# A change to a kernel

A Trainium2 kernel in raw Bass. Each change is traced through the code before it is run; then its result is given, and at the end why.

## The inputs

The reference program's inputs, by name, type and shape:

~~~text
L0_attn_hidden_states: float32 [2, 1024, 512]
L0_attn_Wq: float32 [512, 1024]
L0_attn_Wk: float32 [512, 1024]
L0_attn_Wv: float32 [512, 2048]
L0_attn_Wg: float32 [512, 2048]
L0_attn_Ws: float32 [512, 1024]
L0_attn_Wo: float32 [2048, 512]
L0_attn_g_norm_weight: float32 [128]
L0_ffn_w_router: float32 [2, 512]
L0_ffn_w_fc: float32 [2, 2048, 512]
L0_ffn_w_proj: float32 [2, 512, 2048]
~~~

## The kernel

This version passes the check below. Parts that the changes do not touch are left out, as marked.

~~~python
from contextlib import ExitStack
import concourse.bass as bass
from concourse import mybir
F32 = mybir.dt.float32
F32R = mybir.dt.float32r
I32 = mybir.dt.int32
ALU = mybir.AluOpType
ACT = mybir.ActivationFunctionType
AX = mybir.AxisListType
P = 128
BATCH, SEQ, D = 2, 1024, 512
TOK = BATCH * SEQ
TILES = TOK // P
KC = D // P
EPS = 1e-5
EXPERTS, HIDDEN = 2, 2048
# ... lines 17 to 25 stand in the diff
GATHERS = 6
AHEAD = 2
assert HT % RING == 0 and HT == TILES and TILES == RT * GT
# ... lines 29 to 31 left out
UNIT = 512
UC = UNIT // CHUNK
UNITS = TOK // UNIT
HALVES = SEQ // UNIT
# ... lines 36 to 40 left out
PIECES = [(0, QKS // 2), (QKS // 2, QKS // 2), (QKS, PIECE), (QKS + PIECE, PIECE), (QKS + VG, WO)]
def phase_constants(nc, top):
# ... lines 43 to 49 left out
    const_done = top.enter_context(nc.semaphore("const_done"))
# ... lines 51 to 67 left out
def choose(dve, step, r, at, is1_done):
    dve.tensor_scalar(r["is1"][:, at], r["gap"][:, at], 0.0, None, ALU.is_lt).then_inc(is1_done, 1)
    step(dve.scalar_tensor_tensor(out=r["base"][:, at], in0=r["gap"][:, at], scalar=0.0, in1=r["rest"][:, at], op0=ALU.is_lt, op1=ALU.mult))
    step(dve.tensor_tensor(r["base"][:, at], r["base"][:, at], r["tok"][:, at], ALU.add))
def place(dve, step, r, at, later, total, rank_mm, n, rows_ready):
    dve.wait_ge(rank_mm, n)
    step(dve.tensor_tensor_scan(out=r["cum"][:, at], data0=total, data1=r["zero"][:, at],
                                initial=r["cum"][:, at.start - 1:at.start] if at.start else 0.0, op0=ALU.add, op1=ALU.add))
# ... lines 76 to 81 stand in the diff
        sb = lambda n, s, d=F32: ctx.enter_context(nc.sbuf_tensor(tag + n, s, d))
        sem = lambda n: top.enter_context(nc.semaphore(tag + n))
        wdiff = norms["wdiff"]
# ... lines 85 to 101 stand in the diff
            r_loaded, var_ready, rstd_done, shift_done = sem("rt_r_loaded"), sem("rt_var_ready"), sem("rt_rstd_done"), sem("rt_shift_done")
        xn_done = sem("rt_xn_done")
        mag_done = sem("rt_mag_done")
        em_done = sem("rt_em_done")
# ... lines 106 to 112 stand in the diff
        w_hi = sb("ff_w_hi", [P, RING, 2 * D], F32R)
        w_lo = sb("ff_w_lo", [P, RING, 2 * D], F32R)
        xg = sb("ff_xg", [P, GT, D])
        xT_hi = sb("ff_xT_hi", [P, KC, GROUP], F32R)
        xT_lo = sb("ff_xT_lo", [P, KC, GROUP], F32R)
        square = sb("ff_square", [P, 2, GROUP])
        factor = sb("ff_factor", [P, 2, GROUP])
        a = sb("ff_a", [P, 2, GROUP])
        a_hi = sb("ff_a_hi", [P, RING, GROUP], F32R)
# ... lines 122 to 131 stand in the diff
        w_lo_done = sem("ff_w_lo_done")
        x_turned = sem("ff_x_turned")
        x_hi_done = sem("ff_x_hi_done")
        x_lo_done = sem("ff_x_lo_done")
        up_done = sem("ff_up_done")
        square_done = sem("ff_square_done")
        factor_done = sem("ff_factor_done")
        a_done = sem("ff_a_done")
        a_hi_done = sem("ff_a_hi_done")
        a_lo_done = sem("ff_a_lo_done")
        down_done = sem("ff_down_done")
        y_act = sem("ff_y_act")
        y_dve = sem("ff_y_dve")
        y_stored = sem("ff_y_stored")
        y_free = sem("ff_y_free")
        if y_out is not None:
            marks = sb("rt_marks", [P, TILES, 2])
# ... lines 149 to 152 left out
            marks_ready, marked, late_loaded, late_known = sem("rt_marks_ready"), sem("rt_marked"), sem("ff_late_loaded"), sem("ff_late_known")
            added, stored = sem("ff_added"), sem("ff_stored")
# ... lines 155 to 179 stand in the diff
            def load_w(tile0, t):
                sp.dma_start(stage[:, t % RING, :], wff[bass.ds(tile0 + t % HT, 1), :, :].rearrange("a p n -> (a p) n")).then_inc(w_loaded[t % RING], 16)
            sp.wait_ge(table_ready, 1)
# ... lines 183 to 203 stand in the diff
                            sp.dma_start(late[:, :, :], sorted_marks[bass.ds(row, BLOCK), :].rearrange("(i p) c -> p i c", p=P)).then_inc(late_loaded, 16)
                    if takes_piece(j, t):
                        piece = t // piece_step - 1
                        col, width_p = PIECES[piece]
                        if piece > 0:
# ... lines 209 to 216 stand in the diff
                for i in range(TILES):
                    sp.wait_ge(added, i + 1)
                    sp.dma_start(y_out[i * P:(i + 1) * P, :], xres[:, i, :]).then_inc(stored, 16)
                sp.wait_ge(stored, 16 * TILES)
        @block.gpsimd
# ... lines 222 to 228 stand in the diff
                pool.wait_ge(rstd_done, g + 1)
                pool.tensor_tensor(shift[:, tiles(g)], nmean[:, tiles(g)], rstd[:, tiles(g)], ALU.mult).then_inc(shift_done, 1)
            def scatter(g):
# ... lines 232 to 244 stand in the diff
                for i in range(TILES):
# ... lines 246 to 252 stand in the diff
                    pool.indirect_dma_start(out=ring[i % GATHERS], out_offset=None, in_=slot_rows,
                                            in_offset=bass.IndirectOffsetOnAxis(ap=gather_row[:, i:i + 1], axis=0)).then_inc(loaded[i % GATHERS], 16)
                pool.wait_ge(late_known, 1)
                pool.wait_ge(stored, 16 * TILES)
                for i in range(BLOCK // P):
                    pool.indirect_dma_start(out=y[:, i, :], out_offset=None, in_=y_out,
                                            in_offset=bass.IndirectOffsetOnAxis(ap=late_i[:, i:i + 1], axis=0)).then_inc(back_loaded, 16)
# ... lines 260 to 264 left out
            def slot_body(j, width, after):
                if y_out is not None and not after:
                    finish()
                    return
                for t in range(HT):
                    if takes_piece(j, t):
                        piece = t // piece_step
                        col, width_p = PIECES[piece]
# ... lines 273 to 298 stand in the diff
                act.activation(w_hi[:, t % RING, :], stage[:, t % RING, :], ACT.Copy).then_inc(w_hi_done, 1)
# ... lines 300 to 306 stand in the diff
            act.wait_ge(down_done, RING)
            for t in range(AHEAD):
                split_w(0, t)
# ... lines 310 to 338 stand in the diff
        @block.vector
        def _(dve):
            n = [0]
            def step(ins):
                n[0] += 1
                ins.then_inc(dve_step, 1)
                dve.wait_ge(dve_step, n[0])
            def statistics(g):
                dve.wait_ge(in_loaded[g], 16)
                for i in range(g * RT, (g + 1) * RT):
                    last = dve.bn_stats(stats[:, i, :], xres[:, i, :])
                step(last)
                for i in range(g * RT, (g + 1) * RT):
                    last = dve.bn_aggr(mv[:, i, :], stats[:, i, :])
# ... lines 353 to 417 stand in the diff
                                  ALU.subtract).then_inc(w_lo_done, 1)
            def split_x(j, width, k0, k1):
# ... lines 420 to 423 left out
            dve.sem_inc(w_lo_done, RING)
            dve.sem_inc(y_dve, 1)
            dve.sem_inc(factor_done, 2)
# ... lines 427 to 433 stand in the diff
                                         in1=xres[:, i, :], op0=ALU.mult, op1=ALU.add).then_inc(added, 1)
            def slot_body(j, width, after):
                finishes = y_out is not None and not after
                if finishes:
# ... lines 438 to 463 stand in the diff
                    dve.wait_ge(down_done, j * HT + HT + RING)
                    for i in range(BLOCK // P):
                        dve.scalar_tensor_tensor(out=y[:, i, :], in0=ps_y[i][:, :], scalar=late[:, i, 1:2], in1=y[:, i, :],
                                                 op0=ALU.mult, op1=ALU.add).then_inc(back_added, 1)
# ... lines 468 to 487 stand in the diff
                    last.then_inc(x_turned, 1)
# ... lines 489 to 494 stand in the diff
                    pe.wait_ge(square_done, j * HT + t + 1)
                    pe.wait_ge(factor_done, j * HT + t + 1)
                    parts = ((w_lo, xT_hi), (w_hi, xT_lo), (w_hi, xT_hi))
                    for k in range(KC):
                        if t == 0:
                            pe.wait_ge(x_lo_done, j * KC + k + 1)
                        for n, (w, x) in enumerate(parts):
                            last = pe.matmul(ps_h[t % 2][:, 0:width], w[:, r, k * P:(k + 1) * P], x[:, k, 0:width],
                                             start=(k == 0 and n == 0), stop=(k == KC - 1 and n == 2))
                    last.then_inc(up_done, 1)
                def down(t):
# ... lines 506 to 523 stand in the diff
                        turn_x(j + 1, after, 2, KC)
                    down(t)
# ... lines 526 to 532 stand in the diff
        xT_hi = sb("at_xT_hi", [P, KC, TOK], F32R)
        xT_lo = sb("at_xT_lo", [P, KC, TOK], F32R)
        stage, w_hi, w_lo = aw["stage"], aw["hi"], aw["lo"]
# ... lines 536 to 573 left out
        rt_step, is1_done, rank_mm, rows_ready, scattered = (
            sem("at_rt_step"), sem("at_is1_done"), sem("at_rank_mm"), sem("at_rows_ready"), sem("at_scattered"))
# ... lines 576 to 581 left out
        tiles = lambda m: slice(m * UC, (m + 1) * UC)
# ... lines 583 to 642 left out
                def norm(k):
                    for h in range(2):
                        cols = slice(h * UC, (h + 1) * UC)
                        pool.wait_ge(ms_done, count(i, k, 2, h + 1))
                        pool.tensor_tensor(coef[:, cols], ms[:, cols], c["minus_half"][:, cols], ALU.pow).then_inc(coef_done, 1)
# ... lines 648 to 759 left out
        def _(dve):
# ... lines 761 to 765 left out
            def step(ins):
                n_steps[0] += 1
                ins.then_inc(rt_step, 1)
                dve.wait_ge(rt_step, n_steps[0])
# ... lines 770 to 843 left out
            def pair(i, last_pair):
                for k in range(UNITS):
# ... lines 846 to 913 left out
                            last = dve.tensor_tensor_reduce(out=rt_spare[t % UC], in0=rt_xn[t % UC], in1=norms["wdiff"][:], scale=1.0, scalar=0.0,
                                                            op0=ALU.mult, op1=ALU.add, accum_out=routing["gap"][:, t:t + 1])
# ... lines 916 to 925 left out
                    for b in range(2):
                        for cc, h in ((2 * b, 0), (2 * b, 1), (2 * b + 1, 0), (2 * b + 1, 1)):
                            last = dve.scalar_tensor_tensor(out=u[:, h, cc, :], in0=R[h][:, cc * P:(cc + 1) * P], scalar=coef[:, 4 * h + cc:4 * h + cc + 1],
                                                            in1=gate[:, k % 2, cc, h * DV:(h + 1) * DV], op0=ALU.mult, op1=ALU.mult)
# ... lines 930 to 935 stand in the diff
                        dve.wait_ge(u_hi, count(i, k, 2, b + 1))
                        dve.tensor_tensor(uT_lo[:, b, :, :].rearrange("p h t -> p (h t)"), R[2 + b][:, :],
                                          uT_hi[:, b, :, :].rearrange("p h t -> p (h t)").bitcast(F32), ALU.subtract).then_inc(u_lo, 1)
# ... lines 939 to 1125 left out
def macaron(nc, x, wff, router, watt, gnorm, out):
    sorted_rows = nc.dram_tensor("sorted_rows", [TOK, D], F32, kind="Internal").ap()
    sorted_marks = nc.dram_tensor("sorted_marks", [TOK, 2], F32, kind="Internal").ap()
    slot_rows = nc.dram_tensor("slot_rows", [TOK + BLOCK, D], F32, kind="Internal").ap()
    with ExitStack() as top:
        sb = lambda n, s, d=F32: top.enter_context(nc.sbuf_tensor(n, s, d))
        c = phase_constants(nc, top)
        xres = sb("xres", [P, TILES, D])
        norms = {"mv": sb("mv", [P, TILES, 2])}
        for n in ("vare", "nmean", "rstd", "shift"):
            norms[n] = sb(n, [P, TILES])
# ... lines 1137 to 1143 stand in the diff
            aw[n] = top.enter_context(nc.semaphore("at_" + n))
        loaded = [top.enter_context(nc.semaphore(f"loaded{n}")) for n in range(GATHERS)]
        half_weight = sb("half_weight", [P, TILES])
        gather_row = sb("gather_row", [P, TILES], I32)
        slot_table = sb("slot_table", [P, 2, 8], I32)
        def feed_forward(tag, x_in, *to_out):
# ... lines 1150 to 1156 stand in the diff
    import concourse.bacc as bacc
# ... lines 1158 to 1181 left out
~~~

## The check

Each version is built for the chip and then run in the instruction-level simulator with its race detector on. The run must end, and the outputs must be finite and agree with the reference within bounds. A version can fail by a data race, a semaphore race, a deadlock, NaN or inf, wrong values, a read of memory that it has not written, or a refusal by the build. The simulator fills memory that was never written with NaN and refuses most reads of bytes that still belong to an earlier tile. The race detector takes semaphore waits and drains, with what follows from them, as order. Queue order serves between TensorE's matmuls and transposes, except in the row-tile case below; on another engine it does not order a compute instruction's write after an earlier compute instruction's read, whatever the distance. It also counts as data races, when nothing orders them, two engines on one PSUM bank and 32-partition quadrant, reads included; two matmuls from different row tiles of one tiling mode into one bank and quadrant; and two Pool instructions in which different Q7 cores both read or both write the same 16 partitions, the cores being counted from each operand's start partition. A wait on an engine's compute instruction covers its earlier compute instructions. Most reads of SBUF or PSUM bytes last written under another tensor's name are refused, padding included.

## Change 1, to the kernel above

~~~diff
--- before.py
+++ after.py
@@ -17,9 +17,11 @@
 HT = HIDDEN // P
 GROUP = 512
 GROUPS = TOK // GROUP
-SLOTS = GROUPS + 1
-BLOCK = GROUP // 2
-BLOCKS = TOK // BLOCK
+WIDTHS = (GROUP, GROUP, GROUP, GROUP // 2, GROUP // 2, P)
+SLOTS = len(WIDTHS)
+EDGE = SLOTS - 1
+BLOCK = P
+BLOCKS = 2 * GROUP // BLOCK
 GT = GROUP // P
 RT = 4
 RING = 4
@@ -76,6 +78,19 @@
     step(dve.tensor_tensor(r["behind"][:, at], later, r["cum"][:, at], ALU.subtract))
     dve.tensor_tensor(r["row_i"][:, at], r["base"][:, at], r["behind"][:, at], ALU.add).then_inc(rows_ready, 1)
     step(dve.tensor_tensor(r["pos"][:, at], r["base"][:, at], r["behind"][:, at], ALU.add))
+def early_slot(dve, step, r, slot_table, n, ready):
+    back, want, seen = r["back"], r["want"], r["cum"][:, (n + 2) * RT - 1:(n + 2) * RT]
+    if n == 0:
+        step(dve.tensor_scalar(back[:, 0:1], seen, float(GROUP), None, ALU.is_gt))
+        dve.tensor_scalar(slot_table[:, 1, 0:1], back[:, 0:1], float(TOK - GROUP), None, ALU.mult)
+    else:
+        step(dve.tensor_scalar(want[:, 0:1], back[:, 0:1], float(GROUP), float(GROUP), ALU.mult, ALU.add))
+        step(dve.tensor_tensor(back[:, 1:2], seen, want[:, 0:1], ALU.is_gt))
+        step(dve.tensor_scalar(want[:, 1:2], back[:, 0:1], -float(GROUP), float(GROUP), ALU.mult, ALU.add))
+        dve.scalar_tensor_tensor(out=slot_table[:, 1, 1:2], in0=back[:, 1:2], scalar=float(2 * GROUP), in1=want[:, 1:2], op0=ALU.mult, op1=ALU.add)
+    last = dve.tensor_scalar(slot_table[:, 0, n:n + 1], back[:, n:n + 1], float(HT), None, ALU.mult)
+    if ready is not None:
+        last.then_inc(ready, 1)
 def phase_feed_forward(nc, top, tag, c, x_in, router, wff, watt, xres, norms, r, aw, half_weight, gather_row, slot_table, sorted_rows, slot_rows,
                        loaded=None, sorted_marks=None, y_out=None):
     with ExitStack() as ctx:
@@ -85,17 +100,22 @@
         rows = sb("rt_router", [P, EXPERTS, D]) if x_in is not None else None
         stats = sb("rt_stats", [P, TILES, 6])
         mv, vare, nmean, rstd, shift = (norms[n] for n in ("mv", "vare", "nmean", "rstd", "shift"))
-        gap, is1, cum, zero, tok, rest, behind, pos, row_i, slot = (r[n] for n in (
-            "gap", "is1", "cum", "zero", "tok", "rest", "behind", "pos", "row_i", "slot"))
+        gap, is1, cum, zero, tok, rest, behind, pos, row_i, edges = (r[n] for n in (
+            "gap", "is1", "cum", "zero", "tok", "rest", "behind", "pos", "row_i", "edges"))
         mag = sb("rt_mag", [P, TILES])
         em = sb("rt_em", [P, TILES])
         if x_in is not None:
             tok_i = sb("rt_tok_i", [P, TILES], I32)
-            slot_i = sb("rt_slot_i", [P, BLOCKS], I32)
+            edges_i = sb("rt_edges_i", [P, BLOCKS], I32)
+            late_x = sb("rt_late_x", [P, 2, D])
+        else:
+            junk = sb("rt_junk", [P, 2, D])
         blocks = sb("rt_blocks", [P, BLOCKS])
+        rest_rows = sb("rt_rest_rows", [P, 2])
         border = sb("rt_border", [P, 6])
+        reach = sb("rt_reach", [P, 2])
         inside = sb("rt_inside", [P, TILES])
-        table = sb("rt_table", [P, 2, 8])
+        table = sb("rt_table", [P, 2, SLOTS])
         in_loaded = [sem(f"rt_in_loaded{i}") for i in range(TILES // RT)] if x_in is not None else []
         if x_in is not None:
             iota_done = sem("rt_iota")
@@ -106,7 +126,7 @@
         is1_done = sem("rt_is1_done")
         rank_mm = sem("rt_rank_mm")
         rows_ready = sem("rt_rows_ready")
-        scattered = sem("rt_scattered")
+        scattered = {g: sem(f"rt_scattered{g}") for g in range(0 if x_in is not None else TILES // RT - 1, TILES // RT)}
         table_ready = sem("rt_table_ready")
         dve_step = sem("rt_dve_step")
         stage = sb("ff_stage", [P, RING, 2 * D])
@@ -122,10 +142,12 @@
         a_lo = sb("ff_a_lo", [P, RING, GROUP], F32R)
         y = sb("ff_y", [P, GT, D])
         xn_rest = sb("ff_xn_rest", [P, TILES - 2 * GT - 2, D])
+        xe = xg[:, GT - 1, :].rearrange("p (k t) -> p k t", k=KC)
         ps_y = [ctx.enter_context(nc.psum_tensor(f"{tag}ff_ps_y{t}", [P, D], F32)) for t in range(GT)]
         ps_h = [ctx.enter_context(nc.psum_tensor(f"{tag}ff_ps_h{t}", [P, GROUP], F32)) for t in range(2)]
         ps_x = [ctx.enter_context(nc.psum_tensor(f"{tag}ff_ps_x{t}", [P, GROUP], F32)) for t in range(2)]
-        ps_later, ps_total = [b[:, 0:RT] for b in ps_y], [b[:, RT:2 * RT] for b in ps_y]
+        rank_bank = [ps_y[0], ps_y[1], ps_x[0], ps_x[1]]
+        ps_later, ps_total = [b[:, 0:RT] for b in rank_bank], [b[:, RT:2 * RT] for b in rank_bank]
         w_loaded = [sem(f"ff_w_loaded{r}") for r in range(RING)]
         x_loaded = sem("ff_x_loaded")
         w_hi_done = sem("ff_w_hi_done")
@@ -155,25 +177,26 @@
             back_loaded, back_added, back_stored = sem("ff_back_loaded"), sem("ff_back_added"), sem("ff_back_stored")
         block = ctx.enter_context(nc.Block())
         steps = range(0 if x_in is not None else TILES // RT - 1, TILES // RT)
-        tiles_here = len(steps) * RT
+        at_once = [g for g in steps if g < 2]
+        with_slot = [g for g in steps if g >= 2]
+        KNOWN = 3
+        y_copied = [sum(max(w // P // 2, 1) for w in WIDTHS[:j]) for j in range(SLOTS + 1)]
         tiles = lambda g: slice(g * RT, (g + 1) * RT)
         piece_step = HT // (len(PIECES) - 1)
-        takes_piece = lambda j, t: x_in is not None and isinstance(j, int) and j == GROUPS - 1 and t % piece_step == 0
+        takes_piece = lambda j, t: x_in is not None and j == EDGE - 3 and t % piece_step == 0
         def normed(i):
-            for room in (xg, y, a):
-                if i < room.shape[1]:
-                    return room[:, i, :]
-                i -= room.shape[1]
-            return xn_rest[:, i, :]
+            if i < 2 * GT:
+                return (xg, y)[i // GT][:, i % GT, :]
+            return late_x[:, i - 2 * GT, :] if i < 2 * GT + 2 else xn_rest[:, i - 2 * GT - 2, :]
+        def edge_a(t):
+            return a[:, t % 2, (t // 2 % 2) * P:(t // 2 % 2 + 1) * P]
         def all_slots(engine, slot_body):
-            with engine.Fori(0, GROUPS - 1) as j:
-                slot_body(j, GROUP, GROUP)
-            slot_body(GROUPS - 1, GROUP, BLOCK)
-            slot_body(GROUPS, BLOCK, 0)
+            for j in range(SLOTS):
+                slot_body(j, WIDTHS[j], WIDTHS[j + 1] if j < EDGE else 0)
         @block.sync
         def _(sp):
             if x_in is not None:
-                for g in steps:
+                for g in range(TILES // RT):
                     sp.dma_start(xres[:, tiles(g), :], x_in.rearrange("(i p) d -> p i d", p=P)[:, tiles(g), :]).then_inc(in_loaded[g], 16)
                     if g == 0:
                         sp.dma_start(rows[:, :, :], router.rearrange("e d -> (e d)").partition_broadcast(P).rearrange("p (e d) -> p e d", e=EXPERTS)).then_inc(r_loaded, 16)
@@ -183,21 +206,29 @@
             first = sp.value_load(slot_table[0:1, 0, 0:1], min_val=0, max_val=HT)
             for t in range(AHEAD):
                 load_w(first, t)
-            sp.wait_ge(scattered, 16 * tiles_here)
-            sp.dma_start(xg[:, :, :], sorted_rows[0:GROUP, :].rearrange("(i p) d -> p i d", p=P)).then_inc(x_loaded, 16)
+            row0 = sp.value_load(slot_table[0:1, 1, 0:1], min_val=0, max_val=TOK - GROUP)
+            for g in at_once:
+                sp.wait_ge(scattered[g], 16 * RT)
+            sp.dma_start(xg[:, :, :], sorted_rows[bass.ds(row0, GROUP), :].rearrange("(i p) d -> p i d", p=P)).then_inc(x_loaded, 16)
             for t in range(AHEAD, RING):
                 load_w(first, t)
             def slot_body(j, width, after):
-                tile0 = sp.value_load(slot_table[0:1, 0, bass.ds(j, 1)], min_val=0, max_val=HT)
-                if after:
-                    tile0_next = sp.value_load(slot_table[0:1, 0, bass.ds(j + 1, 1)], min_val=0, max_val=HT)
+                first_slot = j == 0
+                tile0 = sp.value_load(slot_table[0:1, 0, j:j + 1], min_val=0, max_val=HT)
+                if after and not first_slot:
+                    sp.wait_ge(table_ready, KNOWN)
+                    tile0_next = sp.value_load(slot_table[0:1, 0, j + 1:j + 2], min_val=0, max_val=HT)
                 for t in range(RING, HT + RING):
                     if after and t == 2 * RING:
                         sp.wait_ge(x_turned, j * KC + KC)
-                        if after == GROUP:
-                            row = (j + 1) * GROUP
+                        if first_slot:
+                            sp.wait_ge(table_ready, 2)
+                            tile0_next = sp.value_load(slot_table[0:1, 0, 1:2], min_val=0, max_val=HT)
+                            if x_in is not None:
+                                sp.wait_ge(scattered[2], 16 * RT)
                         else:
-                            row = sp.value_load(slot_table[0:1, 1, GROUPS:SLOTS], min_val=0, max_val=TOK - BLOCK)
+                            sp.wait_ge(scattered[3], 16 * RT)
+                        row = sp.value_load(slot_table[0:1, 1, j + 1:j + 2], min_val=0, max_val=TOK - after)
                         sp.dma_start(xg[:, 0:after // P, :], sorted_rows[bass.ds(row, after), :].rearrange("(i p) d -> p i d", p=P)).then_inc(x_loaded, 16)
                         if y_out is not None and after == BLOCK:
                             sp.wait_ge(marked, 16 * TILES)
@@ -209,8 +240,11 @@
                             sp.wait_ge(aw["piece_lo"], piece + 1)
                         sp.dma_start(aw["stage"][:, 0:width_p], watt[0, :, col:col + width_p]).then_inc(aw["piece_loaded"], 16)
                     if after or t < HT:
-                        sp.wait_ge(w_hi_done, j * HT + t + 1)
-                        sp.wait_ge(w_lo_done, j * HT + t + 1)
+                        if j < EDGE:
+                            sp.wait_ge(w_hi_done, j * HT + t + 1)
+                            sp.wait_ge(w_lo_done, j * HT + t + 1)
+                        else:
+                            sp.wait_ge(down_done, j * HT + t + 1)
                         load_w(tile0 if t < HT else tile0_next, t)
             all_slots(sp, slot_body)
             if y_out is not None:
@@ -222,7 +256,7 @@
         def _(pool):
             if x_in is not None:
                 pool.iota(tok_i[:], pattern=[[P, TILES]], base=0, channel_multiplier=1).then_inc(iota_done, 1)
-                pool.iota(slot_i[:], pattern=[[1, BLOCKS]], base=0, channel_multiplier=0).then_inc(iota_done, 1)
+                pool.iota(edges_i[:], pattern=[[P, BLOCKS]], base=P, channel_multiplier=0).then_inc(iota_done, 1)
             def norm(g):
                 pool.wait_ge(var_ready, g + 1)
                 pool.tensor_tensor(rstd[:, tiles(g)], vare[:, tiles(g)], c["minus_half"][:, tiles(g)], ALU.pow).then_inc(rstd_done, 1)
@@ -232,13 +266,15 @@
                 pool.wait_ge(rows_ready, g - steps[0] + 1)
                 for i in range(g * RT, (g + 1) * RT):
                     pool.indirect_dma_start(out=sorted_rows, out_offset=bass.IndirectOffsetOnAxis(ap=row_i[:, i:i + 1], axis=0),
-                                            in_=normed(i), in_offset=None).then_inc(scattered, 16)
+                                            in_=normed(i), in_offset=None).then_inc(scattered[g], 16)
+            for g in at_once:
+                norm(g)
+            for g in at_once:
+                scatter(g)
             if x_in is not None:
-                norm(0)
-                norm(1)
-            for g in steps:
-                if x_in is not None and g + 2 in steps:
-                    norm(g + 2)
+                for g in with_slot:
+                    norm(g)
+            for g in with_slot:
                 scatter(g)
             if y_out is not None:
                 pool.wait_ge(marks_ready, 1)
@@ -246,7 +282,7 @@
                     pool.indirect_dma_start(out=sorted_marks, out_offset=bass.IndirectOffsetOnAxis(ap=row_i[:, i:i + 1], axis=0),
                                             in_=marks[:, i, :], in_offset=None).then_inc(marked, 16)
             def finish():
-                pool.wait_ge(scattered, 16 * tiles_here)
+                pool.wait_ge(scattered[3], 16 * RT)
                 for i in range(TILES):
                     if i >= GATHERS:
                         pool.wait_ge(added, i - GATHERS + 1)
@@ -273,26 +309,40 @@
                         pool.wait_ge(aw["piece_hi"], piece + 1)
                         pool.tensor_tensor(aw["lo"][:, col:col + width_p], aw["stage"][:, 0:width_p],
                                            aw["hi"][:, col:col + width_p].bitcast(F32), ALU.subtract).then_inc(aw["piece_lo"], 1)
-                pool.wait_ge(y_act, j * 2 + width // P // 2 + 1)
-                pool.wait_ge(y_dve, j * 2 + width // P // 2 + 1)
-                pool.dma_start(slot_rows[bass.ds(j * GROUP, width), :].rearrange("(i p) d -> p i d", p=P), y[:, 0:width // P, :]).then_inc(y_stored, 16)
+                pool.wait_ge(y_act, y_copied[j + 1] + 1)
+                pool.wait_ge(y_dve, y_copied[j + 1] + 1)
+                if after:
+                    pool.wait_ge(table_ready, 1 if j == 0 else KNOWN)
+                    to = pool.value_load(slot_table[0:1, 1, j:j + 1], min_val=0, max_val=TOK - width)
+                else:
+                    to = TOK
+                pool.dma_start(slot_rows[bass.ds(to, width), :].rearrange("(i p) d -> p i d", p=P), y[:, 0:width // P, :]).then_inc(y_stored, 16)
                 pool.wait_ge(y_stored, j * 16 + 16)
                 pool.sem_inc(y_free, 1)
             pool.sem_inc(y_free, 1)
             if x_in is not None:
                 pool.sem_inc(aw["piece_lo"], 1)
             all_slots(pool, slot_body)
-            pool.wait_ge(scattered, 16 * tiles_here)
+            for g in steps:
+                pool.wait_ge(scattered[g], 16 * RT)
         @block.scalar
         def _(act):
-            for g in steps:
+            def norm_rows(g):
                 if x_in is not None:
                     act.wait_ge(shift_done, g + 1)
                 for i in range(g * RT, (g + 1) * RT):
                     act.activation(normed(i), xres[:, i, :], ACT.Identity, bias=shift[:, i:i + 1],
                                    scale=rstd[:, i:i + 1]).then_inc(xn_done, 1)
-            act.wait_ge(mag_done, 1)
-            act.activation(em[:], mag[:], ACT.Exp, scale=-1.0).then_inc(em_done, 1)
+            def beside(t):
+                if t == 0 and 2 in with_slot:
+                    norm_rows(2)
+                if t == 2:
+                    norm_rows(3)
+                if t == 12:
+                    act.wait_ge(mag_done, 1)
+                    act.activation(em[:], mag[:], ACT.Exp, scale=-1.0).then_inc(em_done, 1)
+            for g in at_once:
+                norm_rows(g)
             def split_w(j, t):
                 act.wait_ge(w_loaded[t % RING], (j * (HT // RING) + t // RING + 1) * 16)
                 act.wait_ge(down_done, j * HT + t + 1)
@@ -300,7 +350,7 @@
             def split_x(j, width, k0, k1):
                 for k in range(k0, k1):
                     act.wait_ge(x_turned, j * KC + k + 1)
-                    act.activation(xT_hi[:, k, 0:width], ps_x[k % 2][:, 0:width], ACT.Copy).then_inc(x_hi_done, 1)
+                    act.activation(xT_hi[:, k, 0:width] if j < EDGE else xe[:, k, :], ps_x[k % 2][:, 0:width], ACT.Copy).then_inc(x_hi_done, 1)
             act.sem_inc(w_hi_done, RING)
             act.sem_inc(y_act, 1)
             act.sem_inc(square_done, 2)
@@ -310,29 +360,38 @@
             split_x(0, GROUP, 0, KC)
             def slot_body(j, width, after):
                 for t in range(HT):
-                    if t == 0:
+                    if t == 0 and j < EDGE:
                         split_w(j, AHEAD)
                     act.wait_ge(up_done, j * HT + t + 1)
+                    if j == EDGE and t >= 2:
+                        act.wait_ge(a_done, j * HT + t - 1)
                     act.activation(square[:, t % 2, 0:width], ps_h[t % 2][:, 0:width], ACT.Square).then_inc(square_done, 1)
+                    if j == EDGE:
+                        continue
                     if 0 < t < HT - AHEAD:
                         split_w(j, t + AHEAD)
                     if after and t == HT - 1:
                         split_x(j + 1, after, 0, 2)
                     act.wait_ge(a_done, j * HT + t + 1)
                     act.activation(a_hi[:, t % RING, 0:width], a[:, t % 2, 0:width], ACT.Copy).then_inc(a_hi_done, 1)
-                    if after and t + AHEAD >= HT:
+                    if j + 1 < EDGE and t + AHEAD >= HT:
                         split_w(j, t + AHEAD)
                     if takes_piece(j, t - piece_step // 2):
                         piece = t // piece_step
                         col, width_p = PIECES[piece]
                         act.wait_ge(aw["piece_loaded"], (piece + 1) * 16)
                         act.activation(aw["hi"][:, col:col + width_p], aw["stage"][:, 0:width_p], ACT.Copy).then_inc(aw["piece_hi"], 1)
+                    if j == 0:
+                        beside(t)
                 if after:
                     split_x(j + 1, after, 2, KC)
                 elif y_out is not None:
                     return
                 act.wait_ge(y_free, j + 1)
                 act.wait_ge(down_done, j * HT + HT + RING)
+                if j == EDGE:
+                    act.activation(y[:, 0, 0:D // 2], ps_y[0][:, 0:D // 2], ACT.Copy).then_inc(y_act, 1)
+                    return
                 for i in range(0, width // P, 2):
                     act.activation(y[:, i, :], ps_y[i][:, :], ACT.Copy).then_inc(y_act, 1)
             all_slots(act, slot_body)
@@ -353,65 +412,96 @@
                 step(last)
                 dve.tensor_scalar(nmean[:, tiles(g)], mv[:, tiles(g), 0], -1.0, None, ALU.mult)
                 dve.tensor_scalar(vare[:, tiles(g)], mv[:, tiles(g), 1], EPS, None, ALU.add).then_inc(var_ready, 1)
-            def covered(g):
-                return x_in is not None and g + 2 in steps
-            def route(g):
-                for i in range(g * RT, (g + 1) * RT):
-                    if i == g * RT + RT // 2 and g - 1 in steps and not covered(g - 1):
-                        place_step(g - 1)
+            def gaps(g, tiles_of):
+                for i in tiles_of:
                     dve.wait_ge(xn_done, i - steps[0] * RT + 1)
-                    last = dve.tensor_tensor_reduce(out=(square, square, factor, factor)[i % RT][:, i % 2, :], in0=normed(i), in1=wdiff[:], scale=1.0, scalar=0.0,
+                    out = (square, square, factor, factor)[i % RT][:, i % 2, :] if g < 2 else (rows if x_in is not None else junk)[:, i % 2, :]
+                    last = dve.tensor_tensor_reduce(out=out, in0=normed(i), in1=wdiff[:], scale=1.0, scalar=0.0,
                                                     op0=ALU.mult, op1=ALU.add, accum_out=gap[:, i:i + 1])
-                step(last)
-                choose(dve, step, r, tiles(g), is1_done)
+                return last
+            def route(g, before=None):
+                at = tiles(g)
+                step(gaps(g, range(at.start, at.start + RT // 2)))
+                if before is not None:
+                    place_step(before)
+                step(gaps(g, range(at.start + RT // 2, at.stop)))
+                choose(dve, step, r, at, is1_done)
             def place_step(g):
                 place(dve, step, r, tiles(g), ps_later[g], ps_total[g], rank_mm, 2 * (g - steps[0]) + 2, rows_ready)
             if x_in is not None:
                 dve.memset(zero[:], 0.0)
                 dve.wait_ge(iota_done, 2)
-                dve.tensor_copy(slot[:], slot_i[:])
+                dve.tensor_scalar(edges[:], edges_i[:], 1.0, None, ALU.mult)
                 step(dve.tensor_copy(tok[:], tok_i[:]))
                 dve.tensor_scalar(rest[:], tok[:], -1.0, float(TOK), ALU.mult, ALU.add)
                 statistics(0)
                 dve.wait_ge(r_loaded, 16)
                 step(dve.tensor_tensor(wdiff[:], rows[:, 0, :], rows[:, 1, :], ALU.subtract))
                 statistics(1)
-            for g in steps:
-                route(g)
-                if covered(g):
-                    statistics(g + 2)
-                    place_step(g)
-            place_step(steps[-1])
-            dve.scalar_tensor_tensor(out=mag[:], in0=gap[:], scalar=-1.0, in1=gap[:], op0=ALU.mult, op1=ALU.max).then_inc(mag_done, 1)
-            step(dve.tensor_scalar(border[:, 0:1], cum[:, TILES - 1:TILES], -1.0, float(TOK), ALU.mult, ALU.add))
-            dve.tensor_scalar(blocks[:], slot[:], float(BLOCK), border[:, 0:1], ALU.mult, ALU.is_lt)
-            step(dve.tensor_scalar(table[:, 1, 0:GROUPS], slot[:, 0:GROUPS], float(GROUP), float(BLOCK), ALU.mult, ALU.add))
-            dve.tensor_reduce(border[:, 1:2], blocks[:], op=ALU.add, axis=AX.X)
-            step(dve.tensor_scalar(table[:, 0, 0:GROUPS], table[:, 1, 0:GROUPS], border[:, 0:1], None, ALU.is_ge))
-            step(dve.tensor_reduce(border[:, 2:3], table[:, 0, 0:GROUPS], op=ALU.add, axis=AX.X))
-            step(dve.tensor_scalar(border[:, 2:3], border[:, 2:3], -2.0, float(1 + 2 * GROUPS), ALU.mult, ALU.add))
-            step(dve.tensor_tensor(table[:, 0, GROUPS:SLOTS], border[:, 2:3], border[:, 1:2], ALU.subtract))
-            dve.tensor_copy(border[:, 5:6], table[:, 0, GROUPS:SLOTS])
-            step(dve.tensor_scalar(border[:, 3:4], border[:, 1:2], -1.0, 0.0, ALU.add, ALU.max))
-            step(dve.tensor_scalar(table[:, 1, GROUPS:SLOTS], border[:, 3:4], float(BLOCK), None, ALU.mult))
-            dve.tensor_copy(slot_table[:, 1, GROUPS:SLOTS], table[:, 1, GROUPS:SLOTS])
-            dve.tensor_scalar(slot_table[:, 0, 0:SLOTS], table[:, 0, 0:SLOTS], float(HT), None, ALU.mult).then_inc(table_ready, 1)
-            step(dve.tensor_scalar(behind[:], pos[:], table[:, 1, GROUPS:SLOTS], None, ALU.subtract))
-            step(dve.tensor_scalar(inside[:], behind[:], 0.0, None, ALU.is_ge))
-            step(dve.scalar_tensor_tensor(out=inside[:], in0=behind[:], scalar=float(BLOCK), in1=inside[:], op0=ALU.is_lt, op1=ALU.mult))
-            step(dve.scalar_tensor_tensor(out=inside[:], in0=is1[:], scalar=border[:, 5:6], in1=inside[:], op0=ALU.is_equal, op1=ALU.mult))
-            if y_out is None:
-                step(dve.tensor_scalar(border[:, 4:5], table[:, 1, GROUPS:SLOTS], -1.0, float(TOK), ALU.mult, ALU.add))
-                step(dve.scalar_tensor_tensor(out=pos[:], in0=inside[:], scalar=border[:, 4:5], in1=pos[:], op0=ALU.mult, op1=ALU.add))
-            dve.tensor_copy(gather_row[:], pos[:])
-            dve.wait_ge(em_done, 1)
-            step(dve.tensor_scalar(em[:], em[:], 1.0, None, ALU.add))
-            step(dve.reciprocal(half_weight[:], em[:]))
-            step(dve.tensor_scalar(half_weight[:], half_weight[:], 0.5, None, ALU.mult))
-            if y_out is not None:
-                dve.tensor_copy(marks[:, :, 0], tok[:])
-                step(dve.tensor_tensor(marks[:, :, 1], half_weight[:], inside[:], ALU.mult))
-                dve.tensor_tensor(half_weight[:], half_weight[:], marks[:, :, 1], ALU.subtract).then_inc(marks_ready, 1)
+                route(0)
+                route(1, before=0)
+                place_step(1)
+                early_slot(dve, step, r, slot_table, 0, table_ready)
+                statistics(2)
+                statistics(3)
+            else:
+                dve.sem_inc(table_ready, 2)
+            def beside(t):
+                if 2 in with_slot and t == 1:
+                    route(2)
+                if 2 in with_slot and t == 3:
+                    place_step(2)
+                    early_slot(dve, step, r, slot_table, 1, table_ready)
+                if t == 4:
+                    step(gaps(3, range(3 * RT, 3 * RT + 2)))
+                if t == 5:
+                    step(gaps(3, range(3 * RT + 2, TILES)))
+                    choose(dve, step, r, tiles(3), is1_done)
+                if t == 9:
+                    place_step(3)
+                if t == 10:
+                    late_slots()
+                if t == 13:
+                    weights()
+            def late_slots():
+                dve.scalar_tensor_tensor(out=mag[:], in0=gap[:], scalar=-1.0, in1=gap[:], op0=ALU.mult, op1=ALU.max).then_inc(mag_done, 1)
+                step(dve.tensor_tensor(rest_rows[:, 0:1], r["back"][:, 0:1], r["back"][:, 1:2], ALU.add))
+                dve.tensor_scalar(rest_rows[:, 1:2], rest_rows[:, 0:1], -float(GROUP), float(2 * GROUP), ALU.mult, ALU.add)
+                step(dve.tensor_scalar(border[:, 0:1], cum[:, TILES - 1:TILES], -1.0, float(TOK), ALU.mult, ALU.add))
+                step(dve.tensor_tensor(border[:, 0:1], border[:, 0:1], rest_rows[:, 1:2], ALU.subtract))
+                dve.tensor_scalar(blocks[:], edges[:], border[:, 0:1], None, ALU.is_le)
+                step(dve.tensor_scalar(table[:, 0, 2:3], border[:, 0:1], float(3 * P), None, ALU.is_lt))
+                dve.tensor_reduce(border[:, 1:2], blocks[:], op=ALU.add, axis=AX.X)
+                dve.tensor_reduce(border[:, 2:3], blocks[:, 0:BLOCKS:2], op=ALU.add, axis=AX.X)
+                dve.scalar_tensor_tensor(out=table[:, 1, 2:3], in0=table[:, 0, 2:3], scalar=float(GROUP), in1=rest_rows[:, 1:2], op0=ALU.mult, op1=ALU.add)
+                step(dve.tensor_scalar(reach[:, 0:1], table[:, 0, 2:3], -float(GROUP), float(GROUP), ALU.mult, ALU.add))
+                dve.tensor_tensor(reach[:, 1:2], border[:, 0:1], reach[:, 0:1], ALU.subtract)
+                dve.tensor_tensor(table[:, 1, 3:4], rest_rows[:, 1:2], reach[:, 0:1], ALU.add)
+                step(dve.scalar_tensor_tensor(out=table[:, 0, EDGE:SLOTS], in0=border[:, 2:3], scalar=2.0, in1=border[:, 1:2], op0=ALU.mult, op1=ALU.subtract))
+                dve.tensor_scalar(table[:, 0, 3:4], reach[:, 1:2], float(P), None, ALU.is_lt)
+                dve.tensor_scalar(table[:, 0, 4:5], reach[:, 1:2], float(3 * P), None, ALU.is_lt)
+                dve.tensor_scalar(table[:, 1, 4:5], table[:, 1, 3:4], float(GROUP // 2), None, ALU.add)
+                step(dve.scalar_tensor_tensor(out=border[:, 3:4], in0=border[:, 1:2], scalar=float(P), in1=rest_rows[:, 1:2], op0=ALU.mult, op1=ALU.add))
+                step(dve.tensor_scalar(table[:, 1, EDGE:SLOTS], border[:, 3:4], float(TOK - P), None, ALU.min))
+                dve.tensor_copy(slot_table[:, 1, 2:SLOTS], table[:, 1, 2:SLOTS])
+                dve.tensor_scalar(slot_table[:, 0, 2:SLOTS], table[:, 0, 2:SLOTS], float(HT), None, ALU.mult).then_inc(table_ready, KNOWN - 2)
+            def weights():
+                step(dve.tensor_scalar(behind[:], pos[:], table[:, 1, EDGE:SLOTS], None, ALU.subtract))
+                step(dve.tensor_scalar(inside[:], behind[:], 0.0, None, ALU.is_ge))
+                step(dve.scalar_tensor_tensor(out=inside[:], in0=behind[:], scalar=float(BLOCK), in1=inside[:], op0=ALU.is_lt, op1=ALU.mult))
+                step(dve.scalar_tensor_tensor(out=inside[:], in0=is1[:], scalar=table[:, 0, EDGE:SLOTS], in1=inside[:], op0=ALU.is_equal, op1=ALU.mult))
+                if y_out is None:
+                    step(dve.tensor_scalar(border[:, 4:5], table[:, 1, EDGE:SLOTS], -1.0, float(TOK), ALU.mult, ALU.add))
+                    step(dve.scalar_tensor_tensor(out=pos[:], in0=inside[:], scalar=border[:, 4:5], in1=pos[:], op0=ALU.mult, op1=ALU.add))
+                dve.tensor_copy(gather_row[:], pos[:])
+                dve.wait_ge(em_done, 1)
+                step(dve.tensor_scalar(em[:], em[:], 1.0, None, ALU.add))
+                step(dve.reciprocal(half_weight[:], em[:]))
+                step(dve.tensor_scalar(half_weight[:], half_weight[:], 0.5, None, ALU.mult))
+                if y_out is not None:
+                    dve.tensor_copy(marks[:, :, 0], tok[:])
+                    step(dve.tensor_tensor(marks[:, :, 1], half_weight[:], inside[:], ALU.mult))
+                    dve.tensor_tensor(half_weight[:], half_weight[:], marks[:, :, 1], ALU.subtract).then_inc(marks_ready, 1)
             def split_w(j, t):
                 dve.wait_ge(w_hi_done, j * HT + t + 1 + RING)
                 dve.tensor_tensor(w_lo[:, t % RING, :], stage[:, t % RING, :], w_hi[:, t % RING, :].bitcast(F32),
@@ -427,7 +517,7 @@
             for t in range(AHEAD):
                 split_w(0, t)
             split_x(0, GROUP, 0, KC)
-            behind_by = 3
+            behind_by = 5
             def add_row(i):
                 dve.wait_ge(loaded[i % GATHERS], loaded_before[i % GATHERS] + 16 * (i // GATHERS + 1))
                 dve.scalar_tensor_tensor(out=xres[:, i, :], in0=ring[i % GATHERS], scalar=half_weight[:, i:i + 1],
@@ -438,26 +528,33 @@
                     dve.wait_ge(late_loaded, 16)
                     dve.tensor_copy(late_i[:, :], late[:, :, 0]).then_inc(late_known, 1)
                 for t in range(HT):
-                    if t == 0:
+                    if t == 0 and j < EDGE:
                         split_w(j, AHEAD)
                     dve.wait_ge(square_done, j * HT + t + 3)
                     dve.tensor_scalar(factor[:, t % 2, 0:width], ps_h[t % 2][:, 0:width], 0.0, 0.25, ALU.is_ge, ALU.max).then_inc(factor_done, 1)
                     dve.wait_ge(factor_done, j * HT + t + 3)
-                    dve.tensor_tensor(a[:, t % 2, 0:width], square[:, t % 2, 0:width], factor[:, t % 2, 0:width], ALU.mult).then_inc(a_done, 1)
+                    if j == EDGE and t >= RING:
+                        dve.wait_ge(down_done, j * HT + t + 1)
+                    dve.tensor_tensor(edge_a(t) if j == EDGE else a[:, t % 2, 0:width],
+                                      square[:, t % 2, 0:width], factor[:, t % 2, 0:width], ALU.mult).then_inc(a_done, 1)
                     if finishes and t >= behind_by:
                         late_tiles = t - (HT - behind_by)
                         for i in (t - behind_by,) if late_tiles < 0 else (HT - 2 * behind_by + 2 * late_tiles, HT - 2 * behind_by + 2 * late_tiles + 1):
                             add_row(i)
+                    if j == EDGE:
+                        continue
                     if 0 < t < HT - AHEAD:
                         split_w(j, t + AHEAD)
-                    if after and t == HT - 1:
+                    if j + 1 < EDGE and t == HT - 1:
                         split_x(j + 1, after, 0, 2)
                     dve.wait_ge(a_hi_done, j * HT + t + 1)
                     dve.tensor_tensor(a_lo[:, t % RING, 0:width], a[:, t % 2, 0:width], a_hi[:, t % RING, 0:width].bitcast(F32),
                                       ALU.subtract).then_inc(a_lo_done, 1)
-                    if after and t + AHEAD >= HT:
+                    if j + 1 < EDGE and t + AHEAD >= HT:
                         split_w(j, t + AHEAD)
-                if after:
+                    if j == 0:
+                        beside(t)
+                if j + 1 < EDGE:
                     split_x(j + 1, after, 2, KC)
                 if finishes:
                     dve.wait_ge(back_loaded, 16 * (BLOCK // P))
@@ -468,20 +565,27 @@
                     return
                 dve.wait_ge(y_free, j + 1)
                 dve.wait_ge(down_done, j * HT + HT + RING)
+                if j == EDGE:
+                    dve.tensor_copy(y[:, 0, D // 2:D], ps_y[0][:, D // 2:D]).then_inc(y_dve, 1)
+                    return
                 for i in range(1, width // P, 2):
                     dve.tensor_copy(y[:, i, :], ps_y[i][:, :]).then_inc(y_dve, 1)
             all_slots(dve, slot_body)
         @block.tensor
         def _(pe):
-            for g in steps:
+            def rank(g):
                 pe.wait_ge(is1_done, g - steps[0] + 1)
                 pe.matmul(ps_later[g], c["later"][:], is1[:, tiles(g)], start=True, stop=True).then_inc(rank_mm, 1)
                 pe.matmul(ps_total[g], c["ones"][:], is1[:, tiles(g)], start=True, stop=True).then_inc(rank_mm, 1)
+            for g in at_once:
+                rank(g)
             def turn_x(j, width, k0, k1, first=False):
                 if k0 == 0:
                     pe.wait_ge(x_loaded, j * 16 + 16)
                 for k in range(k0, k1):
-                    if not first or k >= 2:
+                    if j == EDGE:
+                        pe.wait_ge(x_hi_done, j * KC + k - 1)
+                    elif not first or k >= 2:
                         pe.wait_ge(x_lo_done, j * KC + k - 1)
                     for i in range(width // P):
                         last = pe.transpose(ps_x[k % 2][:, i * P:(i + 1) * P], xg[:, i, k * P:(k + 1) * P], c["ident"][:])
@@ -489,6 +593,21 @@
             pe.sem_inc(down_done, RING)
             turn_x(0, GROUP, 0, KC, first=True)
             def slot_body(j, width, after):
+                def up_edge(t):
+                    r = t % RING
+                    pe.wait_ge(w_loaded[r], (j * (HT // RING) + t // RING + 1) * 16)
+                    pe.wait_ge(square_done, j * HT + t + 1)
+                    pe.wait_ge(factor_done, j * HT + t + 1)
+                    for k in range(KC):
+                        if t == 0:
+                            pe.wait_ge(x_hi_done, j * KC + k + 1)
+                        last = pe.matmul(ps_h[t % 2][:, 0:P], stage[:, r, k * P:(k + 1) * P], xe[:, k, :], start=(k == 0), stop=(k == KC - 1))
+                    last.then_inc(up_done, 1)
+                def down_edge(t):
+                    pe.wait_ge(a_done, j * HT + t + 1)
+                    if t == 0:
+                        pe.wait_ge(y_act, y_copied[j] + 1)
+                    pe.matmul(ps_y[0][:, :], edge_a(t), stage[:, t % RING, D:2 * D], start=(t == 0), stop=(t == HT - 1)).then_inc(down_done, 1)
                 def up(t):
                     r = t % RING
                     pe.wait_ge(w_lo_done, j * HT + t + 1 + RING)
@@ -506,18 +625,34 @@
                     r = t % RING
                     pe.wait_ge(a_lo_done, j * HT + t + 1)
                     if t == 0:
-                        pe.wait_ge(y_act, j * 2 + 1)
-                        pe.wait_ge(y_dve, j * 2 + 1)
+                        pe.wait_ge(y_act, y_copied[j] + 1)
+                        pe.wait_ge(y_dve, y_copied[j] + 1)
+                        if j == 0 and at_once:
+                            pe.wait_ge(rows_ready, len(at_once))
                     for i in range(width // P):
                         for n, (x, w) in enumerate(((a_lo, w_hi), (a_hi, w_lo), (a_hi, w_hi))):
                             last = pe.matmul(ps_y[i][:, :], x[:, r, i * P:(i + 1) * P], w[:, r, D:2 * D],
                                              start=(t == 0 and n == 0), stop=(t == HT - 1 and n == 2))
                     last.then_inc(down_done, 1)
+                if j == EDGE:
+                    for t in range(HT + AHEAD):
+                        if t < HT:
+                            up_edge(t)
+                        if t >= AHEAD:
+                            down_edge(t - AHEAD)
+                    return
                 for t in range(AHEAD):
                     up(t)
                 for t in range(HT):
                     if t + AHEAD < HT:
                         up(t + AHEAD)
+                    if j == 0:
+                        if t == 2 and 2 in with_slot:
+                            rank(2)
+                        if t == 7:
+                            rank(3)
+                        if t == HT - 4:
+                            pe.wait_ge(rows_ready, len(steps))
                     if after and t == HT - 4:
                         turn_x(j + 1, after, 0, 2)
                     if after and t == HT - 1:
@@ -526,7 +661,7 @@
             all_slots(pe, slot_body)
 HK_STEPS = [UC if k % HALVES == 0 else UC - 1 for k in range(UNITS)]
 HK_AT = [sum(HK_STEPS[:k]) for k in range(UNITS + 1)]
-def phase_attention(nc, top, c, watt, gnorm, slot_rows, gather_row, half_weight, xres, norms, routing, loaded, sorted_rows, aw):
+def phase_attention(nc, top, c, watt, gnorm, slot_rows, gather_row, half_weight, slot_table, xres, norms, routing, loaded, sorted_rows, aw):
     with ExitStack() as ctx:
         sb = lambda n, s, d=F32: ctx.enter_context(nc.sbuf_tensor(n, s, d))
         sem = lambda n: top.enter_context(nc.semaphore(n))
@@ -930,6 +1065,8 @@
                         last.then_inc(u_done, 1)
                     if last_pair and k > 0:
                         place(dve, step, routing, tiles(k - 1), rt_later, rt_total, rank_mm, 2 * k, rows_ready)
+                        if k >= 2:
+                            early_slot(dve, step, routing, slot_table, k - 2, None)
                     for b in range(2):
                         if more and b == 1:
                             gate_make(i, k + 1, 2)
@@ -1137,7 +1274,9 @@
         norms["wdiff"] = sb("wdiff", [P, D])
         routing = {n: sb("rt_" + n, [P, TILES], I32 if n == "row_i" else F32) for n in (
             "gap", "is1", "cum", "zero", "tok", "rest", "base", "behind", "pos", "row_i")}
-        routing["slot"] = sb("rt_slot", [P, BLOCKS])
+        routing["edges"] = sb("rt_edges", [P, BLOCKS])
+        for n in ("back", "want"):
+            routing[n] = sb("rt_" + n, [P, 2])
         aw = {"stage": sb("at_stage", [P, PIECE]),
               "hi": sb("at_w_hi", [P, QKS + VG + WO], F32R), "lo": sb("at_w_lo", [P, QKS + VG + WO], F32R)}
         for n in ("piece_loaded", "piece_hi", "piece_lo"):
@@ -1150,7 +1289,7 @@
             phase_feed_forward(nc, top, tag, c, x_in, router, wff, watt, xres, norms, routing, aw, half_weight, gather_row, slot_table,
                                sorted_rows, slot_rows, *to_out)
         feed_forward("first_", x)
-        phase_attention(nc, top, c, watt, gnorm, slot_rows, gather_row, half_weight, xres, norms, routing, loaded, sorted_rows, aw)
+        phase_attention(nc, top, c, watt, gnorm, slot_rows, gather_row, half_weight, slot_table, xres, norms, routing, loaded, sorted_rows, aw)
         feed_forward("last_", None, loaded, sorted_marks, out)
 def kernel(**inputs):
     import numpy as np
~~~

### Trace

1. Hunks in order.
- Constants: WIDTHS = 512, 512, 512, 256, 256, 128; SLOTS 6, EDGE 5, BLOCK 128, BLOCKS 8.
- `early_slot`: writes `slot_table` columns 0 and 1, `back`, `want`.
- New tiles `edges_i`, `late_x`, `junk`, `rest_rows`, `reach`; `scattered` becomes one semaphore per group.
- `xe` is a view of `xg[:, 3, :]`; rank outputs of groups 2 and 3 move to `ps_x`.
- `all_slots` is unrolled; `y_copied` = [0, 2, 4, 6, 7, 8, 9]; pieces move to slot 2.
- SP: rows come from the table; edge-slot weight loads wait on `down_done`.
- Pool: per-group scatter, store row from the table.
- ACT and DVE: routing of groups 2 and 3 inside slot 0 (`beside`); the edge slot skips the splits; the edge `y` copy is halved between the two engines.
- PE: `rank`, `up_edge`, `down_edge` on plain `stage`, `xe`, `edge_a`.
- Attention calls `early_slot`; `edges`, `back`, `want` are allocated.

2. Does slot 0 of the first phase deadlock? Pool runs norm 0, 1, scatter 0, 1, then norm 2, 3. DVE gives `rows_ready` 1 and 2 in `route(1, before=0)` and `place_step(1)`, then `statistics(2)` and `(3)` before its `split_w`. ACT `norm_rows(2)` at t=0 needs `shift_done` 3, available after that. DVE `route(2)` at t=1 needs `xn_done` up to 12, given at ACT t=0. PE `rank(2)` at t=2 comes after up(4) and down(1); up(4) needs `w_lo_done` 9, from DVE `split_w(0, 4)` at its t=2, after `route(2)`. DVE `place_step(2)` at t=3 follows the `a_lo` of t=3, which needs only up(3). `rank(3)` at PE t=7 needs `choose` at DVE t=5, and `place_step(3)` is at t=9. PE waits for `rows_ready` 4 at t=12. SP at t=8 waits `table_ready` 2 (DVE t=3) and `scattered[2]`; DVE t=3 needs tile 5, loaded earlier at SP t=5. The chain has no cycle.

3. Rank banks. `rank(2)` writes `ps_x[0]` after the k=2 transpose was read by ACT and DVE: up(0) waited `x_lo_done` 1 to 4, and DVE's `split_x` (body left out) precedes those increments. `turn_x(1)` overwrites `ps_x` only after `pe.wait_ge(rows_ready, len(steps))`; the `behind` instruction that reads `later` is stepped before `rows_ready` rises. `ps_y[0]`, `ps_y[1]` are closed by `pe.wait_ge(rows_ready, len(at_once))`. In the last phase `len(steps)` is 1 and `rank_mm` target is 2, matching one `rank(3)`.

4. Reuse of `xg` and `y` as normed rows. The `xg` load waits `scattered[0]`, `scattered[1]` at 64 each, which follow `rows_ready` and hence DVE's gap reads. ACT's `y` write at the end of slot 0 follows `down_done`, which follows `x_loaded`, which follows those scatters. Tiles 8, 9 use `late_x`, tiles 10 to 15 `xn_rest[0..5]` (size 16 − 8 − 2 = 6). In the last phase only tiles 12 to 15 are used, so `late_x` is never named. `junk`/`rows` outputs alternate i % 2 with a `step` after each pair.

5. `table_ready` counts. First phase: 1, 2, then `KNOWN - 2` = 1 gives 3. Last phase: `sem_inc` 2, then 3. SP reads column 0 after 1, column 1 after 2, the rest after 3. `slot_table[:, 1, 0:1]` is covered because the increment sits on a later DVE instruction. The counts agree.

6. Slots 4 to 5, weights. At j=4, `j + 1 < EDGE` is false, so no split covers edge tiles 0 and 1. SP j=4, t=16 waits `w_hi_done` 81; the count is 4 + 80 splits = 84, and 81 means tile 12 of slot 4 is split, freeing stage slot 0. SP j=5, t=4 waits `down_done` 85 = 4 + 80 + 1, i.e. down_edge(0), which follows up_edge(0) in PE order. `up_edge` waits `w_loaded[r]` = (20 + t//4 + 1)·16; t=0 gives 336, the 21st load on ring 0. Correct.

7. `xe`. Slot 4's input (256 rows) fills `xg[:, 0:2]`, the edge input `xg[:, 0:1]`; `xg[:, 3]` was last read by the transposes for slot 2, long covered through `x_turned`. `turn_x(5)` waits `x_hi_done` 19, 20, 21, 22. For k=0, DVE's read of `ps_x` for slot 4 is covered by up(0) of slot 4 waiting `x_lo_done` 20. Operands `stage`, `xe`, `edge_a` are all F32 in SBUF, a consistent pair; the Trainium skill gives fp32 PSUM output and N ≤ 512, and `ps_y[0][:, :]` is 512 columns.

8. Edge `square`, `factor`, `a`. ACT overwrites `square[t % 2]` after `a_done` 80 + t − 1, i.e. the product of t − 2. For t = 0, 1, ACT waited `a_done` 80 in slot 4. `edge_a(t)` repeats every 4; DVE waits `down_done` 80 + t + 1 = down_edge(t − 4), since down_edge(s) gives 85 + s. PE order up0, up1, up2, down0: up2 needs `factor_done` 83, given at DVE t=0. ACT and DVE on `ps_h` are ordered by `square_done` j·HT + t + 3. For t < 4 DVE overwrites `a` read by its own `a_lo` instruction; `square_done` follows `up_done`, and up_edge(0) follows down(15) of slot 4, which waited `a_lo_done` 80. Closed.

9. End of the edge slot, first phase (`y_out` is None, so neither engine returns early). ACT: waits `y_free` 6 and `down_done` 100, then `act.activation(y[:, 0, 0:D // 2], ps_y[0][:, 0:D // 2], ACT.Copy)`. DVE: waits the same `y_free` 6 and `down_done` 100, then `dve.tensor_copy(y[:, 0, D // 2:D], ps_y[0][:, D // 2:D])`. Is either ordered after the other? `ps_y[0]` is [128, 512] fp32, exactly 2 KiB per partition, one bank; both reads span all four quadrants. ACT does not wait on `y_dve`, DVE does not wait on `y_act`, and both are released by the same increment. Before the change ACT took even `i` and DVE odd `i`, separate banks. The Trainium skill, "PSUM — Partial Sum Buffer", states that a ScalarE read and a VectorE read on one bank and quadrant collide even at disjoint columns, and the check counts this as a data race. The pair is unordered on every schedule.

10. Remaining places. `down_edge(0)` waits only `y_act` 9 = `y_copied[5]` + 1, ACT's copy of `ps_y[0]` in slot 4; DVE read `ps_y[1]` there, which the edge does not write. Pool waits 10 on both counters, matching. Slot arithmetic: the remaining 1024 rows are covered by 512 + 256 + 256 plus the 128-row border block; with border 200, slot 2 takes expert 1 at +512, reach is 200, slot 3 expert 0, slot 4 expert 1, the edge block 1 takes expert 2·1 − 1 = 1, correct. SBUF grows about 4 KiB in each feed-forward phase; the total cannot be formed because allocations are left out. The last phase's edge reads `ps_y[0]` from DVE alone.

11. Weighing. No deadlock or count mismatch appeared before slot 5. The certain fault is step 9: two engines reading bank `ps_y[0]` with no order, met at the end of the first feed-forward phase, before any output is compared. A build refusal over space or unrolled register loads is possible but not shown by the printed lines. The forecast is a data race on the PSUM bank.

Verdict before the run: it fails with a data race (chance of passing: 4 in 100).

### Result

The version failed with a data race.

~~~text
PsumBankConflict: PSUM bank conflict (core 0): Activation READ(first_ff_ps_y0) and the earlier DVE READ(first_ff_ps_y0) both use PSUM bank 0, partitions 0-31, and nothing orders them: the earlier instruction is DVE instruction #525 and engine Activation is only synchronized with DVE instructions through #524.
Prior Instruction I-3025 : DVE TensorCopy wait:S[first_ff_down_done]>=100 out=[dt.float32@first_ff_y_set+256:[[2048, 128], [1, 256]]] in=[dt.float32@first_ff_ps_y0_set+256:[[512, 128], [1, 256]]]  update:S[first_ff_y_dve]++1
Current Instruction I-2029 : ACT Activation wait:S[first_ff_down_done]>=100 out=[dt.float32@first_ff_y_set:[[2048, 128], [1, 256]]] in=[dt.float32@first_ff_ps_y0_set:[[512, 128], [1, 256]], 0, 1, 0] func=ActivationFunctionType.Copy  update:S[first_ff_y_act]++1
~~~

## Trying a fix

Step 9 found it: Activation I-2029 and DVE I-3025 both wait for `first_ff_down_done` 100, then read columns 0 to 255 and 256 to 511 of `first_ff_ps_y0`, PSUM bank 0. Nothing puts DVE instruction #525 in order with ACT's copy. One engine must wait for the other's copy.

~~~diff
--- before.py
+++ after.py
@@ -567,4 +567,5 @@
                 dve.wait_ge(down_done, j * HT + HT + RING)
                 if j == EDGE:
+                    dve.wait_ge(y_act, y_copied[j + 1] + 1)
                     dve.tensor_copy(y[:, 0, D // 2:D], ps_y[0][:, D // 2:D]).then_inc(y_dve, 1)
                     return
~~~

ACT raises `y_act` once at the start and 8 times through slot 4, so 10, which is `y_copied[6] + 1`, is reached only by its edge copy. ACT waits for nothing that DVE does after this wait, so no cycle arises, and Pool's targets stay 10. The other printed bank handovers are ordered. The main risk is a fault hidden in attention or the last phase, where the rooms of `ring` are left out. Chance of passing: 77 in 100.

The patched version passed the check.

The run confirms that the wait for `y_act` 10 puts DVE's read of `ps_y[0]` after ACT's copy, that no deadlock follows, and that attention and the last phase, which the forecast held in doubt, pass in the simulator; the patched version was not run on a chip. The patch cures the fault. It gives up the overlap of the two half copies and keeps the split itself. A wait by ACT for `y_dve` 10 would serve in its place; both waits together would deadlock.

## Why change 1 failed

The rule comes from the Trainium skill, "PSUM — Partial Sum Buffer": a ScalarE read and a VectorE read of one bank and quadrant collide even at disjoint columns. A run on the chip would be harmed when the reads overlap: the page reports `PSUM_COLLISION`, status 1004, and wrong data for colliding readers. Before the change, the even and odd `i` kept the two engines in separate banks.

The trace in hindsight. The forecast was right, and step 9 decided it. The numbers hold on recount: `y_copied`, 336, 81 of 84, 85 and 100. One phrase of step 2 says too much: the `a_lo` of t=3 does not need `up(3)` only, because `split_w(0, 5)` stands before it on ACT and DVE, and ACT's part waits for `down_done` 6, which is `down(1)`. PE issues `down(1)` before `rank(2)`, so the step's conclusion that there is no cycle stands. Step 3 rested partly on the left-out body of DVE's `split_x`; step 10 left the space total unformed. The result settles the doubts of steps 10 and 11: the kernel was built and simulated up to the conflict, so neither space nor the unrolled register loads caused a refusal. The patched version keeps the code of steps 2 to 8 unchanged, and its pass supports their closures in the simulator only. The trace named no second fault, and the passing run showed none.

To carry over. When a copy out of PSUM is divided between ScalarE and VectorE, check that the two parts lie in different banks or different 32-partition quadrants, or that one waits on the other; column halves of one [128, 512] fp32 tile share a bank, and a wait common to both engines does not order them.
